# A change to a kernel

A Trainium2 kernel in raw Bass. Each change is traced through the code before it is run; then its result is given, and at the end why.

## The inputs

From the reference program:

~~~python
kernel_name = 'mk_decoder_preln_d1_seqx_r8_92bb44'
~~~

The reference program's inputs, by name, type and shape:

~~~text
x: float32 [8, 256, 256]
ctx_1024: float32 [8, 64, 128]
mask_BxS2_bf1: bool [8, 64]
L0_attn_weight_qkv: float32 [3072, 256]
L0_attn_weight_proj: float32 [256, 2048]
L0_xattn_Wq: float32 [256, 2048]
L0_xattn_Wk: float32 [128, 1024]
L0_xattn_Wv: float32 [128, 1024]
L0_xattn_Wo: float32 [2048, 256]
L0_ffn_gate_kernel: float32 [256, 8]
L0_ffn_w0_kernel: float32 [8, 256, 512]
L0_ffn_w1_kernel: float32 [8, 256, 512]
L0_ffn_wo_kernel: float32 [8, 512, 256]
~~~

## The kernel

This version passes the check below. Parts that the changes do not touch are left out, as marked.

~~~python
from contextlib import ExitStack
import concourse.bass as bass
from concourse import mybir
F32 = mybir.dt.float32
F32R = mybir.dt.float32r
BF16 = mybir.dt.bfloat16
I32 = mybir.dt.int32
U8 = mybir.dt.uint8
ALU = mybir.AluOpType
ACT = mybir.ActivationFunctionType
AX_X = mybir.AxisListType.X
P = 128
EPS = 1e-5
NEG = -1e30
BIG = 3e38
class Split:
    def __init__(self, hi, lo):
        self.hi, self.lo = hi, lo
    def __getitem__(self, at):
        return Split(self.hi[at], self.lo[at])
    def view(self, pattern, **sizes):
        return Split(self.hi.rearrange(pattern, **sizes), self.lo.rearrange(pattern, **sizes))
def mm3(pe, out, lhsT, rhs, first, last):
    pe.matmul(out, lhsT.hi, rhs.hi, start=first, stop=False, skip_group_check=True)
    pe.matmul(out, lhsT.hi, rhs.lo, start=False, stop=False, skip_group_check=True)
    return pe.matmul(out, lhsT.lo, rhs.hi, start=False, stop=last, skip_group_check=True)
class Uses:
    def __init__(self, first, body, quiet=()):
        self.full, self.freed, self.before = {}, {}, {}
        n, f, last = {}, {}, {}
        for part, steps in enumerate((first, body)):
            base_n, base_f = dict(n), dict(f)
            for name, bank in steps:
                key = (part, name)
                self.before[key] = last.get(bank)
                n[bank] = n.get(bank, 0) + 1
                f[bank] = f.get(bank, 0) + (name[0] not in quiet)
                self.full[key], self.freed[key] = n[bank], f[bank]
                last[bank] = name
            if part == 1:
                self.per_full = {b: n[b] - base_n.get(b, 0) for b in n}
                self.per_freed = {b: f[b] - base_f.get(b, 0) for b in f}
                self.last = last
        self.bank = {(part, name): bank for part, steps in enumerate((first, body)) for name, bank in steps}
    def count_full(self, p, name):
        if p is None:
            return self.full[0, name]
        return p * self.per_full[self.bank[1, name]] + self.full[1, name]
    def count_freed(self, p, name):
        if p is None:
            return self.freed[0, name]
        return p * self.per_freed[self.bank[1, name]] + self.freed[1, name]
    def bank_of(self, p, name):
        return self.bank[0 if p is None else 1, name]
class Common:
# ... lines 56 to 63 stand in the diff
    SCALE = float(D) ** -0.5
    UNITS = 2 * NH
    CW = P + 2 * P
    x_all, ident, bank = cm.x_all, cm.ident, cm.bank
    with ExitStack() as ctx:
        def sb(name, shape, dt=F32):
            return ctx.enter_context(nc.sbuf_tensor(name, shape, dt))
        def split(name, shape):
            return Split(sb(name + "_hi", shape, F32R), sb(name + "_lo", shape, F32R))
        def sem(name):
            return cm.sems.enter_context(nc.semaphore("a_" + name))
        causal = sb("causal", [P, CW])
        WqkvT = split("WqkvT", [P, HC, NR * D])
# ... lines 77 to 87 stand in the diff
        prob = sb("prob", [P, 3, CW])
        negmax = sb("negmax", [P, 4, 2])
        rowsum = sb("rowsum", [P, 4, 2])
        rinv = sb("rinv", [P, 4, 2])
        ln_stats = sb("ln_stats", [P, NT, 6])
        ln_mv = sb("ln_mv", [P, NT, 2])
# ... lines 94 to 106 stand in the diff
        half_made = sem("half_made")
        var_ready = sem("var_ready")
        rstd_ready = sem("rstd_ready")
        xn_ready = sem("xn_ready")
        masked_ready = sem("masked_ready")
        exp_done = sem("exp_done")
# ... lines 113 to 130 stand in the diff
        LAST = UNITS + 6
        for s in range(LAST):
            if s < UNITS:
                body.append((("scores", s), ("s0", "s1")[s % 2]))
# ... lines 135 to 144 left out
            if 0 <= s - 3 < UNITS:
                body.append((("pv", s - 3), None))
                h = (s - 3) // 2
                if (s - 3) % 2 == 1 and h >= NH - 2:
                    body.append((("o", h), ("o0", "o1")[h % 2]))
            if 22 <= s < 22 + TT:
                body.append((("next_xn", s - 22), None))
            more = {29: front[0:1], 30: front[1:2], UNITS: front[2:4], UNITS + 1: front[4:6], UNITS + 2: front[6:]}
# ... lines 153 to 165 stand in the diff
            with eng.Fori(0, PAIRS - 1) as p:
                for name, _ in body:
                    run(p, name)
            for name, _ in body:
                if not name[0].startswith("next"):
                    run(PAIRS - 1, name)
        with nc.Block() as block:
# ... lines 173 to 186 stand in the diff
                pool.memset(ident[:], 0.0).then_inc(ident_made, 1)
                pool.memset(causal[:], 0.0).then_inc(mask_made, 1)
                pool.wait_ge(ident_made, 1)
                pool.affine_select(out=ident[:], in_=ident[:], compare_op=ALU.not_equal, fill=1.0, base=0,
                                   pattern=[[-1, P]], channel_multiplier=1).then_inc(ident_made, 1)
                pool.wait_ge(mask_made, 1)
                for at in (0, 2 * P):
                    pool.affine_select(out=causal[:, at:at + P], in_=causal[:, at:at + P], compare_op=ALU.is_ge,
                                       fill=NEG, base=0, pattern=[[-1, P]], channel_multiplier=1)\
# ... lines 196 to 198 left out
                for i, at in enumerate((slice(0, TT), slice(TT, NT))):
                    pool.wait_ge(var_ready, i + 1)
                    pool.tensor_tensor(ln_rstd[:, at], ln_var[:, at], minus_half[:, at], ALU.pow)\
                        .then_inc(rstd_ready, 1)
# ... lines 203 to 212 left out
            @block.scalar
            def _(act):
                def high(p, name):
                    n = uses.bank_of(p, name)
# ... lines 217 to 224 stand in the diff
                    elif name[0] in ("q", "t", "v") or name[0] == "o" and name[1] >= NH - 2:
                        high(p, name)
                    elif name[0] == "scores":
                        s = name[1]
# ... lines 229 to 237 left out
            def _(dve):
                def low(p, name):
                    n = uses.bank_of(p, name)
                    dst, width = dst_of(name)
                    src = bank[n][:, 0:width]
                    if len(dst.lo.shape) == 3:
                        src = src.rearrange("p (a b) -> p a b", a=dst.lo.shape[1])
                    dve.wait_ge(half[n], uses.count_freed(p, name))
                    dve.tensor_tensor(dst.lo, src, dst.hi.bitcast(F32), ALU.subtract).then_inc(free[n], 1)
                def normalize(p, t):
                    xt = x_all[:, bass.ds(p * TT + t, 1), :].rearrange("p a k -> p (a k)")
                    mu = ln_mv[:, bass.ds(p * TT + t, 1), 0]
                    rs = ln_rstd[:, bass.ds(p * TT + t, 1)]
                    dve.tensor_scalar(xn[:, t, :], xt, mu, rs, ALU.subtract, ALU.mult).then_inc(xn_ready, 1)
# ... lines 252 to 254 left out
                def stats(t):
                    dve.bn_stats(ln_stats[:, t, :], x_all[:, t, :]).then_inc(stats_done, 1)
                def mean_and_variance(tiles):
# ... lines 258 to 260 left out
                    dve.wait_ge(stats_done, 2 * tiles[-1] + 2)
                    at = slice(tiles[0], tiles[-1] + 1)
                    dve.tensor_scalar(ln_var[:, at], ln_mv[:, at, 1], EPS, None, ALU.add).then_inc(var_ready, 1)
                dve.wait_ge(x_loaded, 16)
# ... lines 265 to 285 stand in the diff
                    if name[0] == "next":
                        low(p, name[1:])
                    elif name[0] == "next_xn":
                        if name[1] == 0:
                            dve.wait_ge(rstd_ready, 2)
# ... lines 291 to 293 left out
                    elif name[0] == "scores":
                        s = name[1]
                        n = uses.bank_of(p, name)
                        dve.wait_ge(full[n], uses.count_full(p, name))
# ... lines 298 to 307 left out
                    elif name[0] == "residual":
                        for j, n in enumerate(("y0", "y1")):
                            dve.wait_ge(full[n], p + 1)
                            xt = x_all[:, bass.ds(p * TT + 2 * j, 2), :]
# ... lines 312 to 317 left out
            def _(pe):
                def wait_free(p, name):
# ... lines 320 to 325 left out
                    else:
                        pe.wait_ge(free[n], uses.count_freed(p, name) - (name[0] != "scores"))
                def fill(p, name):
# ... lines 329 to 368 stand in the diff
                    what = name[0]
                    if what == "next":
                        if name == ("next", "xt", 0):
                            pe.wait_ge(xn_ready, p * TT + 2 * TT)
                        if name == ("next", "k", 0):
                            wait_copied(p, ("xt", 0))
                            wait_copied(p, ("xt", 1))
# ... lines 376 to 381 left out
                    elif what == "scores":
# ... lines 383 to 389 left out
                        if u == 0:
                            pe.wait_ge(free["q"], uses.count_freed(p, ("q", 1)) - 1)
                        mm3(pe, bank[n][:, 0:P], qT[:, h % 2, b * S:b * S + P], kT[:, g, b * S:b * S + P], True, True)
                        mm3(pe, bank[n][:, P:CW], qT[:, h % 2, b * S + P:b * S + S], kT[:, g, b * S:b * S + S],
                            True, True).then_inc(full[n], 1)
                    elif what == "t":
# ... lines 396 to 401 left out
                        ins.then_inc(full["t"], 1)
                    elif what == "pv":
# ... lines 404 to 417 left out
                        if b == 1:
                            ins.then_inc(full[n], 1)
                    elif what == "proj":
                        h = name[1]
                        wait_copied(p, ("o", h))
                        for t in range(TT):
# ... lines 424 to 427 left out
                            if h == NH - 1 and t % 2 == 1:
                                ins.then_inc(full[y], 1)
                passes(pe, run)
class Order:
    def __init__(self, first, body, final, passes):
        self.at, self.per = {}, {}
        count, last = self._number(0, first, {}, {})
        after, _ = self._number(1, body, count, last)
        for bank, c in after.items():
            self.per[bank] = tuple(b - a for a, b in zip(count.get(bank, (0, 0, 0)), c))
        start = {bank: tuple(a + passes * b for a, b in zip(count.get(bank, (0, 0, 0)), self.per[bank]))
                 for bank in after}
        self._number(2, final, start, last)
    def _number(self, part, steps, count, last):
        count, last = dict(count), dict(last)
        for name, bank, who in steps:
            a, b, c = count.get(bank, (0, 0, 0))
            count[bank] = (a + 1, b + (who == "both"), c + (who != ""))
            self.at[part, name] = (bank, count[bank], last.get(bank), who)
            last[bank] = name
        return count, last
    def _of(self, p, name):
        return self.at[0 if p is None else 2 if isinstance(p, int) else 1, name]
    def _count(self, p, name, which):
        bank, c, _, _ = self._of(p, name)
        return c[which] if p is None or isinstance(p, int) else p * self.per[bank][which] + c[which]
    def bank(self, p, name):
        return self._of(p, name)[0]
    def who(self, p, name):
        return self._of(p, name)[3]
    def full(self, p, name):
        return self._count(p, name, 0)
    def half(self, p, name):
        return self._count(p, name, 1)
    def free(self, p, name):
        return self._count(p, name, 2)
    def before(self, p, name):
        return self._of(p, name)[2]
# ... lines 466 to 473 stand in the diff
    HALF = NH // 2 * S2
    NJ = NH * S2 // P
    x_all, ident, bank = cm.x_all, cm.ident, cm.bank
    with ExitStack() as ctx:
        def sb(name, shape, dt=F32, at=ctx):
            return at.enter_context(nc.sbuf_tensor("b_" + name, shape, dt))
        def split(name, shape):
            return Split(sb(name + "_hi", shape, F32R), sb(name + "_lo", shape, F32R))
# ... lines 482 to 492 stand in the diff
        xnT = split("xnT", [P, HC, TP])
        M = split("M", [P, HC, 2, NH, S2])
        VW = split("VW", [P, NG, 2, HID])
        prob = sb("prob", [P, 2, NH * S2])
        pT = split("pT", [P, 2, NJ, P])
        rowmax = sb("rowmax", [P, 2, NH])
        rowsum = sb("rowsum", [P, 2, NH])
        rinv = sb("rinv", [P, 2, NH])
        ln_stats = sb("ln_stats", [P, TT, 6])
        ln_mv = sb("ln_mv", [P, 2, TT, 2])
# ... lines 503 to 519 stand in the diff
        ctx_masked = sem("ctx_masked")
        stats_done = sem("stats_done")
        var_ready = sem("var_ready")
        rstd_ready = sem("rstd_ready")
# ... lines 524 to 526 left out
        exp_done = sem("exp_done")
        sum_ready = sem("sum_ready")
        rinv_ready = sem("rinv_ready")
# ... lines 530 to 538 stand in the diff
        front += [(("v", i), ("s0", "s1")[i], "act") for i in range(2)]
        front += [(("m", i), rot[(i + 2) % 4], "both") for i in range(NH // 4 * HC)]
        def s_step(t):
# ... lines 542 to 548 left out
        def quiet(*name):
            return [(name, None, "")]
        nxt = [(("next",) + n, b, w) for n, b, w in front]
        body = (s_step(0) + vw_step((0, 1)) + s_step(1) + nxt[2:4] + quiet("next_ln", 0) + quiet("sum", 0)
                + vw_step((2, 3)) + quiet("move", 0) + vw_step((4, 5)) + quiet("sum", 1) + vw_step((6, 7))
# ... lines 554 to 569 stand in the diff
                return {"k": kT, "v": vT}[what][:, 4 * i:4 * i + 4, :], b.rearrange("p (g k) -> p g k", g=4)
            if what == "m":
                h, c = 4 * (i // HC), i % HC
                return (M[:, c, :, h:h + 4, :].view("p b h s -> p h b s"),
                        b.rearrange("p (h b s) -> p h b s", h=4, b=2))
            if what == "vw":
# ... lines 576 to 582 stand in the diff
                for name, _, _ in body:
                    run(p, name)
            for name, _, _ in body:
                if not name[0].startswith("next"):
                    run(PAIRS - 1, name)
# ... lines 588 to 596 stand in the diff
                        return
                    g0 = NG // 2 * name[1]
                    at = ("vw", g0 + 3)
                    sp.wait_ge(free[order.bank(p, at)], order.free(p, at))
# ... lines 601 to 608 left out
            def _(pool):
                pool.memset(minus_half[:], -0.5).then_inc(consts, 1)
                pool.memset(ones_bf[:], 1.0).then_inc(consts, 1)
                def power(count, slot):
                    pool.wait_ge(consts, 2)
                    pool.wait_ge(var_ready, count)
                    pool.tensor_tensor(ln_rstd[:, slot, :], ln_var[:], minus_half[:], ALU.pow).then_inc(rstd_ready, 1)
# ... lines 616 to 627 left out
            def _(act):
                def copy_out(p, name):
                    who = order.who(p, name)
                    if who in ("both", "act"):
                        n = order.bank(p, name)
                        dst, src = dst_of(name)
# ... lines 634 to 640 stand in the diff
                        copy_out(p, name[1:])
                    elif name[0] in ("vw", "t"):
                        copy_out(p, name)
# ... lines 644 to 650 left out
            def _(dve):
                def copy_out(p, name):
                    who = order.who(p, name)
                    n = order.bank(p, name)
                    if who == "both":
                        dst, src = dst_of(name)
                        dve.wait_ge(half[n], order.half(p, name))
                        dve.tensor_tensor(dst.lo, src, dst.hi.bitcast(F32), ALU.subtract).then_inc(free[n], 1)
                    elif who == "dve":
                        dst, src = dst_of(name)
                        dve.wait_ge(full[n], order.full(p, name))
                        dve.tensor_copy(dst, src).then_inc(free[n], 1)
# ... lines 663 to 673 left out
                def normalize(p, q):
                    dve.wait_ge(rstd_ready, q + 1)
                    for t in range(TT):
# ... lines 677 to 695 stand in the diff
                        copy_out(p, name[1:])
                    elif name[0] in ("vw", "t"):
                        copy_out(p, name)
# ... lines 699 to 702 left out
                    elif name[0] == "s" and name[2] == 1:
                        t = name[1]
                        heads = NH // 2
                        banks = [bank[order.bank(p, ("s", t, j))][:].rearrange("p (h s) -> p h s", s=S2)
                                 for j in range(2)]
                        for j in range(2):
                            n = order.bank(p, ("s", t, j))
                            dve.wait_ge(full[n], order.full(p, ("s", t, j)))
                            dve.tensor_reduce(rowmax[:, t % 2, j * heads:(j + 1) * heads], banks[j], AX_X, ALU.max)\
                                .then_inc(max_ready, 1)
                        if t >= 2:
                            for j in range(2):
                                n = order.bank(p, ("t", t - 2, j))
                                dve.wait_ge(full[n], order.full(p, ("t", t - 2, j)))
                        for j in range(2):
                            n = order.bank(p, ("s", t, j))
                            dve.wait_ge(max_ready, p * 2 * TT + (2 * t + j + 1))
                            dve.tensor_tensor(
                                prob[:, t % 2, j * HALF:(j + 1) * HALF].rearrange("p (h s) -> p h s", s=S2), banks[j],
                                rowmax[:, t % 2, j * heads:(j + 1) * heads].unsqueeze(2).to_broadcast([P, heads, S2]),
                                ALU.subtract).then_inc(shifted, 1)
# ... lines 724 to 730 left out
                    elif name[0] == "y":
                        t = name[1]
                        n = order.bank(p, name)
                        dve.wait_ge(full[n], order.full(p, name))
# ... lines 735 to 738 left out
            def _(pe):
                def wait_free(p, name):
# ... lines 741 to 750 left out
                    else:
                        pe.wait_ge(free[n], order.free(p, name) - (order.who(p, name) != ""))
                def wait_copied(p, name):
                    n = order.bank(p, name)
                    pe.wait_ge(free[n], order.free(p, name))
                def fill(p, name):
# ... lines 757 to 770 stand in the diff
                        w = {"k": wk, "v": wv}[what]
                        q = 0 if p is None else p + 1
                        for j in range(4):
                            g = 4 * i + j
                            ins = pe.matmul(bank[n][:, j * P:(j + 1) * P], w[:, g * D:(g + 1) * D],
                                            ctxT[:, bass.ds(q * KP, KP)], start=True, stop=True,
                                            skip_group_check=True)
                    elif what == "m":
                        for j in range(4):
                            h, c = 4 * (i // HC) + j, i % HC
                            ins = pe.matmul(bank[n][:, j * P:(j + 1) * P], WqT[:, h, c * P:(c + 1) * P],
                                            kT[:, h // 2, :], start=True, stop=True, skip_group_check=True)
                    elif what == "vw":
# ... lines 784 to 808 stand in the diff
                for name, _, _ in front:
                    needs(None, name)
                    fill(None, name)
                pe.wait_ge(wo_loaded, 16)
                def run(p, name):
                    what = name[0]
# ... lines 815 to 817 left out
                    elif what == "s":
                        t, j = name[1], name[2]
                        n = order.bank(p, name)
                        if t == 0 and j == 0:
                            for other, b, _ in front[-4:]:
                                pe.wait_ge(free[b], p * order.per[b][2] + order.free(None, other))
# ... lines 824 to 829 left out
                        pe.matmul(bank[n][:].rearrange("p (h s) -> p h s", s=S2), ones_bf[:, :], bias,
                                  start=False, stop=True, skip_group_check=True).then_inc(full[n], 1)
                    elif what == "vw":
                        fill(p, name)
                    elif what == "t":
# ... lines 835 to 838 left out
                        for i in range(4):
                            at = (4 * j + i) * P
                            ins = pe.transpose(bank[n][:, i * P:(i + 1) * P], prob[:, t % 2, at:at + P], ident[:])
                        ins.then_inc(full[n], 1)
                    elif what == "y":
# ... lines 844 to 854 left out
                        ins.then_inc(full[n], 1)
                passes(pe, run)
def feed_forward(nc, cm, gate, w0, w1, wo, xn_rows, y_rows, out):
    E, HID, MLP = w0.shape
    NT, HC = cm.NT, cm.HC
    MC = MLP // P
    GT = 4
    NG = NT // GT
    TOKENS = NT * P
# ... lines 864 to 866 left out
    x_all, ident, bank = cm.x_all, cm.ident, cm.bank
    H0_BANKS, H1_BANKS, XT_BANK, IT_BANK, Y_BANK = ("q", "t"), ("s0", "s1"), "o0", "o1", "y0"
    XN_BANKS, GATE_BANKS = ("s0", "s1", "o0", "o1"), ("y0", "y1")
    def sem(name):
        return cm.sems.enter_context(nc.semaphore("c_" + name))
    with ExitStack() as ctx:
        def sb(name, shape, dt=F32, scope=ctx):
            return scope.enter_context(nc.sbuf_tensor("f_" + name, shape, dt))
# ... lines 875 to 879 left out
        with ExitStack() as scope:
            got = sb("got", [P, 2, NT, HID], F32, scope)
        W = Split(sb("W_hi", [P, 2 * E, WN], F32R), sb("W_lo", [P, 2 * E, WN], F32R))
        with ExitStack() as scope:
            xnT = sb("xnT", [P, 2, HC, GT * P], F32, scope)
            logitsT = sb("logitsT", [E, 2, GT * P], F32, scope)
        Wo = sb("Wo", [P, E, MC, HID])
# ... lines 887 to 940 left out
        w_loaded = [sem("w_loaded%d" % i) for i in range(2 * E)]
        consts, stats_done, var_ready, rstd_ready = sem("consts"), sem("stats_done"), sem("var_ready"), sem("rstd_ready")
# ... lines 943 to 948 left out
        w_hi, w_lo_dve, xn_stored = sem("w_hi"), sem("w_lo_dve"), sem("xn_stored")
# ... lines 950 to 954 left out
        got_loaded = [sem("got_loaded%d" % i) for i in range(NG)]
# ... lines 956 to 978 left out
        def split_lo(eng, i, signal):
            eng.wait_ge(w_hi, i + 1)
            eng.tensor_tensor(W.lo[:, i, :], W.lo[:, i, :].bitcast(F32), W.hi[:, i, :].bitcast(F32), ALU.subtract)\
                .then_inc(signal, 1)
# ... lines 983 to 989 left out
        with nc.Block() as block:
# ... lines 991 to 1076 left out
                def split_hi(i):
                    act.wait_ge(w_loaded[i], 16)
                    act.activation(W.hi[:, i, :], W.lo[:, i, :].bitcast(F32), ACT.Copy).then_inc(w_hi, 1)
# ... lines 1080 to 1125 left out
            def _(dve):
# ... lines 1127 to 1135 left out
                def normalize(g):
                    dve.wait_ge(rstd_ready, g + 1)
                    for t in range(GT * g, GT * (g + 1)):
                        dve.tensor_scalar(xn[:, t, :], x_all[:, t, :], ln_mv[:, t, 0:1], ln_rstd[:, t:t + 1],
                                          ALU.subtract, ALU.mult).then_inc(xn_ready, 1)
# ... lines 1141 to 1227 left out
                dve.tensor_copy(found[:, 0:3, :], bank["s1"][:, 0:3 * TILES].rearrange("p (a j) -> p a j", a=3))\
# ... lines 1229 to 1283 left out
                for g in range(NG):
                    dve.wait_ge(got_loaded[g], 32)
                    for k in range(2):
                        if k == 1:
                            dve.wait_ge(added, (2 * g + 1) * GT)
                        for t in range(g * GT, (g + 1) * GT):
                            dve.scalar_tensor_tensor(x_all[:, t, :], got[:, k, t, :], weight[k][:, t:t + 1],
                                                     x_all[:, t, :], ALU.mult, ALU.add).then_inc(added, 1)
            @block.tensor
            def _(pe):
# ... lines 1294 to 1312 left out
                def transpose_logits(g):
                    pe.wait_ge(gate_copied, g + 1)
                    for t in range(GT):
                        at = (g * GT + t) * E
# ... lines 1317 to 1338 left out
                for t in range(NT):
                    ins = pe.matmul(bank["t"][:, 0:E], ones[:], taken[:, t, :], start=t == 0, stop=t == NT - 1,
                                    skip_group_check=True)
# ... lines 1342 to 1344 left out
                for n in range(2 * NT):
                    pe.matmul(bank["s1"][:, 0:3 * TILES], lane_hot[:, n, :],
                              tile_hot[:, n, :, :].rearrange("p a j -> p (a j)"), start=n == 0, stop=n == 2 * NT - 1,
                              skip_group_check=True)
# ... lines 1349 to 1352 left out
                def xt(q, j):
# ... lines 1354 to 1361 left out
                def hidden(q, j, e, half, banks, full):
# ... lines 1363 to 1366 left out
                    ins.then_inc(full, 1)
# ... lines 1368 to 1401 left out
def decoder_layer(nc, x, ctx_in, mask, w_qkv, w_proj, Wq, Wk, Wv, Wo, gate, w0, w1, wo, out):
    cm = Common()
    cm.x = x
    cm.B, cm.S, cm.HID = x.shape
    cm.HC = cm.HID // P
    cm.NT = cm.B * cm.S // P
    cm.PAIRS = cm.B // 2
    cm.TP = 2 * cm.S
    cm.TT = cm.TP // P
    with ExitStack() as ctx:
        cm.sems = ctx
        cm.bank = {n: ctx.enter_context(nc.psum_tensor("bank_" + n, [P, 512], F32))
                   for n in ("q", "t", "s0", "s1", "o0", "o1", "y0", "y1")}
        cm.x_all = ctx.enter_context(nc.sbuf_tensor("x_all", [P, cm.NT, cm.HID], F32))
        cm.ident = ctx.enter_context(nc.sbuf_tensor("ident", [P, P], F32))
        E, TOP_K, tokens = w0.shape[0], 2, cm.NT * P
# ... lines 1418 to 1448 stand in the diff
        if a.dtype.kind == "b":
            a = a.view(_np.uint8)
        arrays[f"in_{name}_dram"] = a
        args.append(nc.dram_tensor(f"in_{name}_dram", a.shape, _mybir.dt.from_np(a.dtype), kind="ExternalInput").ap())
    for i, (shape, dtype) in enumerate(_OUTS):
        dt = _mybir.dt.from_np(_np.dtype(dtype))
        args.append(nc.dram_tensor(f"out_{i}_dram", shape, dt, kind="ExternalOutput").ap())
# ... lines 1456 to 1458 left out
~~~

## The check

Each version is built for the chip and then run in the instruction-level simulator with its race detector on. The run must end, and the outputs must be finite and agree with the reference within bounds. A version can fail by a data race, a semaphore race, a deadlock, NaN or inf, wrong values, a read of memory that it has not written, or a refusal by the build. The simulator fills memory that was never written with NaN and refuses most reads of bytes that still belong to an earlier tile. The race detector takes semaphore waits and drains, with what follows from them, as order. Queue order serves between TensorE's matmuls and transposes, except in the row-tile case below; on another engine it does not order a compute instruction's write after an earlier compute instruction's read, whatever the distance. It also counts as data races, when nothing orders them, two engines on one PSUM bank and 32-partition quadrant, reads included; two matmuls from different row tiles of one tiling mode into one bank and quadrant; and two Pool instructions in which different Q7 cores both read or both write the same 16 partitions, the cores being counted from each operand's start partition. A wait on an engine's compute instruction covers its earlier compute instructions. Most reads of SBUF or PSUM bytes last written under another tensor's name are refused, padding included.

## Change 1, to the kernel above

~~~diff
--- before.py
+++ after.py
@@ -56,8 +56,8 @@
     pass
 def self_attention(nc, cm, w_qkv, w_proj):
     B, S, HID, NT, D, HC = cm.B, cm.S, cm.HID, cm.NT, P, cm.HC
-    NH = w_proj.shape[1] // D
-    NKV = (w_qkv.shape[0] // D - NH) // 2
+    NH = w_proj.shape[1]
+    NKV = (w_qkv.shape[2] // D - NH) // 2
     QPG = NH // NKV
     NR = NH + 2 * NKV
     PAIRS, TP, TT = cm.PAIRS, cm.TP, cm.TT
@@ -77,11 +77,11 @@
         WprojT = split("WprojT", [P, NH, HID])
         xn = sb("xn", [P, TT, HID])
         xnT = split("xnT", [P, HC, TP])
+        kT = split("kT", [P, NKV, TP])
+        qT = split("qT", [P, 2, TP])
         with ExitStack() as early:
-            stage_proj = early.enter_context(nc.sbuf_tensor("stage_proj", [P, 2, NH * D], F32))
-        kT = split("kT", [P, NKV, TP])
+            stage = early.enter_context(nc.sbuf_tensor("stage", [P, (NR * D * HC + NH * HID) // 1024, 1024], F32))
         v = split("v", [P, TT, NKV * D])
-        qT = split("qT", [P, 2, TP])
         oT = split("oT", [P, 2, TP])
         pT = split("pT", [P, 2, CW])
         masked = sb("masked", [P, 2, CW])
@@ -94,13 +94,20 @@
         ln_var = sb("ln_var", [P, NT])
         ln_rstd = sb("ln_rstd", [P, NT])
         minus_half = sb("minus_half", [P, NT])
-        W_PARTS = 3
+        K_AT, V_AT, Q_AT = 0, NKV * D, 2 * NKV * D
+        QKV_PARTS = [slice(at, at + NKV * D) for at in (K_AT, Q_AT, V_AT)] + \
+                    [slice(at, at + NKV * D) for at in range(Q_AT + NKV * D, NR * D, NKV * D)]
+        PROJ_PARTS = [slice(h, h + 4) for h in range(0, NH, 4)]
+        parts = [WqkvT[:, :, at] for at in QKV_PARTS] + [WprojT[:, at, :] for at in PROJ_PARTS]
+        W_PARTS = len(parts)
+        staged = [stage[:, i, :].rearrange("p (a b) -> p a b", a=part.hi.shape[1]) for i, part in enumerate(parts)]
         full = {n: sem("full_" + n) for n in bank}
         half = {n: sem("half_" + n) for n in bank}
         free = {n: sem("free_" + n) for n in bank}
         x_loaded = sem("x_loaded")
         x_rest_loaded = sem("x_rest_loaded")
-        w_loaded = [sem(f"w_loaded{i}") for i in range(W_PARTS + 1)]
+        w_loaded = [sem(f"w_loaded{i}") for i in range(W_PARTS)]
+        w_hi, w_lo = sem("w_hi"), sem("w_lo")
         ident_made = sem("ident_made")
         mask_made = sem("mask_made")
         stats_done = sem("stats_done")
@@ -113,18 +120,6 @@
         rinv_ready = sem("rinv_ready")
         prob_ready = sem("prob_ready")
         x_updated = sem("x_updated")
-        setup_banks = ("q", "t", "s0", "s1", "o0")
-        stage_qkv = cm.stage[:].rearrange("p (r k) -> p r k", k=HID)
-        fills = []
-        for r in range(0, NR, 4):
-            for c in range(HC):
-                fills.append((WqkvT[:, c, r * P:(r + 4) * P],
-                              [stage_qkv[:, r + i, c * P:(c + 1) * P] for i in range(4)]))
-        QKV_FILLS = len(fills)
-        for h in range(0, NH, 2):
-            fills.append((WprojT[:, h:h + 2, :],
-                          [stage_proj[:, i % 2, (h + i // 2) * P:(h + i // 2 + 1) * P] for i in range(4)]))
-        setup = [(("w", i), setup_banks[i % len(setup_banks)]) for i in range(len(fills))]
         front = ([(("xt", c), "q") for c in range(HC)] + [(("k", g), ("q", "o0")[g % 2]) for g in range(NKV)]
                  + [(("q", 0), "q")])
         body = []
@@ -153,13 +148,11 @@
             body += [(("next",) + name, b) for name, b in more.get(s, [])]
         body.append((("residual",), None))
         real = [(n, b) for n, b in body if b]
-        uses = Uses(setup + front, [((n[1:] if n[0] == "next" else n), b) for n, b in real], quiet=("scores",))
-        w_qkv_v = w_qkv.rearrange("(r p) k -> p r k", p=P)
-        w_proj_v = w_proj.rearrange("(j p) e -> p j e", p=P)
+        uses = Uses(front, [((n[1:] if n[0] == "next" else n), b) for n, b in real], quiet=("scores",))
         x_v = cm.x.rearrange("b (t p) k -> p (b t) k", p=P)
         def dst_of(name):
             what, i = name
-            return {"w": lambda: (fills[i][0], 512), "xt": lambda: (xnT[:, i, :], TP), "k": lambda: (kT[:, i, :], TP),
+            return {"xt": lambda: (xnT[:, i, :], TP), "k": lambda: (kT[:, i, :], TP),
                     "v": lambda: (v[:, i, :], NKV * D), "q": lambda: (qT[:, i % 2, :], TP),
                     "t": lambda: (pT[:, i % 2, :], CW), "o": lambda: (oT[:, i % 2, :], TP)}[what]()
         def passes(eng, run):
@@ -173,14 +166,10 @@
             @block.sync
             def _(sp):
                 sp.dma_start(x_all[:, 0:TT, :], x_v[:, 0:TT, :]).then_inc(x_loaded, 16)
-                part = NR // W_PARTS
-                for i in range(W_PARTS):
-                    at = slice(i * part, (i + 1) * part)
-                    sp.dma_start(stage_qkv[:, at, :], w_qkv_v[:, at, :]).then_inc(w_loaded[i], 16)
-                sp.dma_start(stage_proj[:], w_proj_v).then_inc(w_loaded[W_PARTS], 16)
+                views = [w_qkv[:, :, at] for at in QKV_PARTS] + [w_proj[:, at, :] for at in PROJ_PARTS]
+                for i, view in enumerate(views):
+                    sp.dma_start(staged[i], view).then_inc(w_loaded[i], 16)
                 sp.dma_start(x_all[:, TT:, :], x_v[:, TT:, :]).then_inc(x_rest_loaded, 16)
-                at = ("w", QKV_FILLS - 1)
-                sp.wait_ge(full[uses.bank_of(None, at)], uses.count_full(None, at))
                 cm.load_cross_inputs(sp)
             @block.gpsimd
             def _(pool):
@@ -217,8 +206,19 @@
                     dst, width = dst_of(name)
                     act.wait_ge(full[n], uses.count_full(p, name))
                     act.activation(dst.hi, bank[n][:, 0:width], ACT.Copy).then_inc(half[n], 1)
-                for name, _ in setup + front:
+                def split_hi(i):
+                    act.wait_ge(w_loaded[i], 16)
+                    act.activation(parts[i].hi, staged[i], ACT.Copy).then_inc(w_hi, 1)
+                split_hi(0)
+                split_hi(1)
+                for name, _ in front[:HC]:
                     high(None, name)
+                for i, (name, _) in enumerate(front[HC:]):
+                    high(None, name)
+                    if 2 + i < W_PARTS:
+                        split_hi(2 + i)
+                for i in range(2 + len(front) - HC, W_PARTS):
+                    split_hi(i)
                 def run(p, name):
                     if name[0] == "next":
                         high(p, name[1:])
@@ -265,21 +265,27 @@
                 for t in range(TT):
                     stats(t)
                 mean_and_variance(range(TT))
-                for i, (name, _) in enumerate(setup):
+                def split_lo(i):
+                    dve.wait_ge(w_hi, i + 1)
+                    dve.tensor_tensor(parts[i].lo, staged[i], parts[i].hi.bitcast(F32), ALU.subtract)\
+                        .then_inc(w_lo, 1)
+                dve.wait_ge(rstd_ready, 1)
+                for t in range(TT):
+                    normalize(0, t)
+                split_lo(0)
+                split_lo(1)
+                for name, _ in front[:HC]:
                     low(None, name)
-                    if i == 1:
-                        dve.wait_ge(rstd_ready, 1)
-                        for t in range(TT):
-                            normalize(0, t)
+                for i, (name, _) in enumerate(front[HC:]):
+                    low(None, name)
+                    if 2 + i < W_PARTS:
+                        split_lo(2 + i)
+                for i in range(2 + len(front) - HC, W_PARTS):
+                    split_lo(i)
+                dve.wait_ge(x_rest_loaded, 16)
                 others = list(range(TT, NT))
-                for i, (name, _) in enumerate(front):
-                    low(None, name)
-                    if i >= 1:
-                        if i == 1:
-                            dve.wait_ge(x_rest_loaded, 16)
-                        steps = len(front) - 1
-                        for t in others[(i - 1) * len(others) // steps:i * len(others) // steps]:
-                            stats(t)
+                for t in others:
+                    stats(t)
                 mean_and_variance(others)
                 dve.wait_ge(mask_made, 3)
                 def run(p, name):
@@ -329,40 +335,31 @@
                     what, i = name
                     n = uses.bank_of(p, name)
                     wait_free(p, name)
-                    if what == "w":
-                        for j, src in enumerate(fills[i][1]):
-                            ins = pe.transpose(bank[n][:, j * P:(j + 1) * P], src, ident[:])
-                    elif what == "xt":
+                    if what == "xt":
                         for t in range(TT):
                             ins = pe.transpose(bank[n][:, t * P:(t + 1) * P], xn[:, t, i * P:(i + 1) * P], ident[:])
                     elif what == "v":
                         for c in range(HC):
-                            wv = WqkvT.view("p c (g i d) -> p c g i d", g=NKV, d=D)[:, c, :, QPG + 1, :]
-                            ins = mm3(pe, bank[n][:].rearrange("p (g d) -> p g d", g=NKV),
-                                      xnT[:, c, i * P:(i + 1) * P], wv, c == 0, c == HC - 1)
+                            ins = mm3(pe, bank[n][:], xnT[:, c, i * P:(i + 1) * P], WqkvT[:, c, V_AT:Q_AT],
+                                      c == 0, c == HC - 1)
                     else:
-                        col = {"k": (i * (QPG + 2) + QPG) * D, "q": ((i // QPG) * (QPG + 2) + i % QPG) * D}[what]
+                        col = {"k": K_AT, "q": Q_AT}[what] + i * D
                         for c in range(HC):
                             ins = mm3(pe, bank[n][:], WqkvT[:, c, col:col + D], xnT[:, c, :], c == 0, c == HC - 1)
                     ins.then_inc(full[n], 1)
                 def wait_copied(p, name):
                     pe.wait_ge(free[uses.bank_of(p, name)], uses.count_freed(p, name))
                 pe.wait_ge(ident_made, 2)
-                for name, _ in setup:
-                    i = name[1]
-                    if i == QKV_FILLS:
-                        pe.wait_ge(w_loaded[W_PARTS], 16)
-                    elif i < QKV_FILLS and i % (QKV_FILLS // W_PARTS) == 0:
-                        pe.wait_ge(w_loaded[i // (QKV_FILLS // W_PARTS)], 16)
-                    fill(None, name)
-                for name, _ in setup[-len(setup_banks):]:
-                    wait_copied(None, name)
                 pe.wait_ge(xn_ready, TT)
                 for name, _ in front:
                     if name == ("k", 0):
                         wait_copied(None, ("xt", 0))
                         wait_copied(None, ("xt", 1))
+                        pe.wait_ge(w_lo, 1)
+                    if name == ("q", 0):
+                        pe.wait_ge(w_lo, 2)
                     fill(None, name)
+                pe.wait_ge(w_lo, W_PARTS)
                 for name, _ in front[HC:]:
                     wait_copied(None, name)
                 def run(p, name):
@@ -466,8 +463,8 @@
 def cross_attention(nc, cm, ctx_in, mask, Wq, Wk, Wv, Wo):
     HID, NT, HC, PAIRS, TP, TT, S = cm.HID, cm.NT, cm.HC, cm.PAIRS, cm.TP, cm.TT, cm.S
     D = P
-    S2, DV = ctx_in.shape[1:]
-    NH = Wq.shape[1] // D
+    S2 = mask.shape[1]
+    NH = Wq.shape[1]
     NG = Wk.shape[1] // D
     KP = 2 * S2
     SCALE = float(D) ** -0.5
@@ -482,11 +479,7 @@
         def sem(name):
             return cm.sems.enter_context(nc.semaphore("b_" + name))
         VWs = split("VWs", [P, NG, 2 * HID])
-        WqT = sb("WqT", [P, NH, HID])
-        wk = sb("wk", [P, NG * D])
-        wv = sb("wv", [P, NG * D])
         wo = sb("wo", [P, NH, HID])
-        ctxT = sb("ctxT", [P, PAIRS * KP])
         kT = sb("kT", [P, NG, KP])
         vT = sb("vT", [P, NG, KP])
         xn = sb("xn", [P, TT, HID])
@@ -503,17 +496,14 @@
         ln_var = sb("ln_var", [P, TT])
         ln_rstd = sb("ln_rstd", [P, 2, TT])
         minus_half = sb("minus_half", [P, TT])
-        mask_u8 = sb("mask_u8", [1, PAIRS * KP], U8)
         mask_bf = sb("mask_bf", [1, PAIRS * KP], BF16)
         bias_bf = sb("bias_bf", [1, PAIRS * KP], BF16)
         ones_bf = sb("ones_bf", [1, P], BF16)
-        keep = sb("keep", [P, PAIRS])
-        stage, ctx_sb = cm.Wq_staged, cm.ctx_staged
+        keep = sb("keep", [P, PAIRS * KP])
+        WqT, wk, wv, ctxT, keep_u8 = cm.WqT, cm.wk, cm.wv, cm.ctxT, cm.keep_u8
         full = {n: sem("full_" + n) for n in bank}
         half = {n: sem("half_" + n) for n in bank}
         free = {n: sem("free_" + n) for n in bank}
-        small_loaded = sem("small_loaded")
-        kv_loaded = sem("kv_loaded")
         wo_loaded = sem("wo_loaded")
         consts = sem("consts")
         mask_ready = sem("mask_ready")
@@ -530,9 +520,6 @@
         prob_ready = sem("prob_ready")
         VW_moved = sem("VW_moved")
         y_added = sem("y_added")
-        setup = [(("keep", 0), "y0", "dve")] + \
-                [(("w", i), ("q", "t", "s0", "s1")[i % 4], ("act", "dve")[i % 2]) for i in range(NH * HC // 4)] + \
-                [(("ctx", 0), "o0", "act")]
         rot = ("q", "t", "s0", "s1")
         front = [(("xt", c), ("q", "t")[c], "both") for c in range(HC)]
         front += [(("k", i), ("q", "t")[i], "act") for i in range(2)]
@@ -554,16 +541,12 @@
                 + quiet("move", 1) + nxt[4:6] + quiet("next_xn", 0) + t_step(0) + s_step(2) + t_step(1) + s_step(3)
                 + quiet("sum", 2) + y_step(0) + y_step(1) + nxt[0:2] + quiet("sum", 3)
                 + t_step(2) + nxt[6:8] + y_step(2) + nxt[8:11] + t_step(3) + nxt[11:] + y_step(3))
-        order = Order(setup + front, [((n[1:] if n[0] == "next" else n), b, w) for n, b, w in body if b],
+        order = Order(front, [((n[1:] if n[0] == "next" else n), b, w) for n, b, w in body if b],
                       [(n, b, w) for n, b, w in body if b and n[0] != "next"], PAIRS - 1)
         def dst_of(name):
             what, i = name[0], name[1]
             n = name_bank[name]
             b = bank[n][:]
-            if what == "w":
-                return WqT[:, 2 * i:2 * i + 2, :], b.rearrange("p (h k) -> p h k", h=2)
-            if what == "ctx":
-                return ctxT[:], b
             if what == "xt":
                 return xnT[:, i, :], b
             if what in ("k", "v"):
@@ -576,7 +559,7 @@
                 return VWs[:, i, :], b
             if what == "t":
                 return (pT[:, i % 2, 4 * name[2]:4 * name[2] + 4, :], b.rearrange("p (j q) -> p j q", j=4))
-        name_bank = {name: b for name, b, _ in setup + front}
+        name_bank = {name: b for name, b, _ in front}
         name_bank.update({(n[1:] if n[0] == "next" else n): b for n, b, _ in body if b})
         def passes(eng, run):
             with eng.Fori(0, PAIRS - 1) as p:
@@ -588,9 +571,6 @@
         with nc.Block() as block:
             @block.sync
             def _(sp):
-                sp.dma_start(mask_u8[:], mask.rearrange("(a b) s -> a (b s)", a=1)).then_inc(small_loaded, 16)
-                sp.dma_start(wk[:], Wk).then_inc(kv_loaded, 16)
-                sp.dma_start(wv[:], Wv).then_inc(kv_loaded, 16)
                 sp.dma_start(wo[:], Wo.rearrange("(h p) n -> p h n", p=P)).then_inc(wo_loaded, 16)
                 def run(p, name):
                     if name[0] != "move":
@@ -634,7 +614,7 @@
                         act.wait_ge(full[n], order.full(p, name))
                         act.activation(dst.hi if who == "both" else dst, src, ACT.Copy)\
                             .then_inc(half[n] if who == "both" else free[n], 1)
-                for name, _, _ in setup + front:
+                for name, _, _ in front:
                     copy_out(None, name)
                 def run(p, name):
                     if name[0] == "next":
@@ -677,19 +657,14 @@
                         dve.tensor_scalar(xn[:, t, :], tile(p, t), ln_mv[:, 0, t, 0:1], ln_rstd[:, 0, t:t + 1],
                                           ALU.subtract, ALU.mult).then_inc(xn_ready, 1)
                 layer_norm_stats(0, 0)
-                dve.wait_ge(small_loaded, 16)
-                dve.wait_ge(cm.ctx_loaded, 16)
-                dve.tensor_copy(mask_bf[:], mask_u8[:]).then_inc(mask_ready, 1)
-                dve.wait_ge(mask_ready, 1)
+                dve.wait_ge(cm.cross_loaded, 16 * 5)
+                dve.tensor_copy(keep[:], keep_u8[:]).then_inc(mask_ready, 1)
+                dve.tensor_copy(mask_bf[:], keep_u8[0:1, :]).then_inc(mask_ready, 1)
+                dve.wait_ge(mask_ready, 2)
+                dve.tensor_tensor(ctxT[:], ctxT[:], keep[:], ALU.mult).then_inc(ctx_masked, 1)
                 dve.tensor_scalar(bias_bf[:], mask_bf[:], -1.0, -NEG, ALU.add, ALU.mult).then_inc(mask_ready, 1)
-                dve.wait_ge(full["y0"], 1)
-                dve.tensor_copy(keep[:], bank["y0"][:, 0:PAIRS]).then_inc(free["y0"], 1)
-                dve.wait_ge(free["y0"], 1)
-                for p in range(PAIRS):
-                    dve.tensor_scalar(ctx_sb[:, p, :], ctx_sb[:, p, :], keep[:, p:p + 1], None, ALU.mult)\
-                        .then_inc(ctx_masked, 1)
                 normalize(0, 0)
-                for name, _, _ in setup[1:] + front:
+                for name, _, _ in front:
                     copy_out(None, name)
                 def run(p, name):
                     if name[0] == "next":
@@ -757,14 +732,7 @@
                     what, i = name[0], name[1]
                     n = order.bank(p, name)
                     wait_free(p, name)
-                    if what == "w":
-                        for j in range(4):
-                            h, c = 2 * i + j // 2, j % 2
-                            ins = pe.transpose(bank[n][:, j * P:(j + 1) * P], stage[:, c, h * P:(h + 1) * P], ident[:])
-                    elif what == "ctx":
-                        for j in range(PAIRS):
-                            ins = pe.transpose(bank[n][:, j * P:(j + 1) * P], ctx_sb[:, j, :], ident[:])
-                    elif what == "xt":
+                    if what == "xt":
                         for t in range(TT):
                             ins = pe.transpose(bank[n][:, t * P:(t + 1) * P], xn[:, t, i * P:(i + 1) * P], ident[:])
                     elif what in ("k", "v"):
@@ -784,25 +752,14 @@
                         ins = pe.matmul(bank[n][:], vT[:, i, :], wo[:, 2 * i:2 * i + 2, :].rearrange("p h n -> p (h n)"),
                                         start=True, stop=True, skip_group_check=True)
                     ins.then_inc(full[n], 1)
-                pe.wait_ge(mask_ready, 2)
+                pe.wait_ge(mask_ready, 3)
                 pe.wait_ge(consts, 2)
-                for p in range(PAIRS):
-                    ins = pe.matmul(bank["y0"][:, p:p + 1], mask_bf[:, p * KP:(p + 1) * KP], ones_bf[:, 0:1],
-                                    start=True, stop=True, skip_group_check=True)
-                ins.then_inc(full["y0"], 1)
-                pe.wait_ge(cm.wq_loaded, 16)
-                for name, _, _ in setup[1:]:
-                    if name[0] == "ctx":
-                        pe.wait_ge(ctx_masked, PAIRS)
-                    fill(None, name)
-                for name, _, _ in setup[-5:]:
-                    wait_copied(None, name)
                 def needs(p, name):
                     q = 0 if p is None else p + 1
                     if name == ("xt", 0):
                         pe.wait_ge(xn_ready, q * TT + TT)
                     if name == ("k", 0) and p is None:
-                        pe.wait_ge(kv_loaded, 32)
+                        pe.wait_ge(ctx_masked, 1)
                     if name == ("m", 0):
                         wait_copied(p, ("k", 0))
                         wait_copied(p, ("k", 1))
@@ -1418,31 +1375,48 @@
         tiles = TOP_K * cm.NT + E - 1
         xn_rows = nc.dram_tensor("xn_rows", [tokens, cm.HID], F32).ap()
         y_rows = nc.dram_tensor("y_rows", [TOP_K * tokens + tiles * P, cm.HID], F32).ap()
-        with ExitStack() as early:
-            cm.stage = early.enter_context(nc.sbuf_tensor("stage", [P, w_qkv.shape[0] // P * cm.HID], F32))
-            cm.wq_loaded, cm.ctx_loaded = ctx.enter_context(nc.semaphore("wq_loaded")), \
-                ctx.enter_context(nc.semaphore("ctx_loaded"))
-            wq_cols, ctx_cols = cm.HC * Wq.shape[1], cm.PAIRS * ctx_in.shape[2]
-            cm.Wq_staged = cm.stage[:, 0:wq_cols].rearrange("p (c n) -> p c n", c=cm.HC)
-            cm.ctx_staged = cm.stage[:, wq_cols:wq_cols + ctx_cols].rearrange("p (a d) -> p a d", a=cm.PAIRS)
+        cross_width = cm.PAIRS * 2 * mask.shape[1]
+        with ExitStack() as cross:
+            def sb(name, shape, dt=F32):
+                return cross.enter_context(nc.sbuf_tensor(name, shape, dt))
+            cm.WqT = sb("WqT", [P, Wq.shape[1], cm.HID])
+            cm.wk, cm.wv = sb("wk", [P, Wk.shape[1]]), sb("wv", [P, Wv.shape[1]])
+            cm.ctxT = sb("ctxT", [P, cross_width])
+            cm.keep_u8 = sb("keep_u8", [P, cross_width], U8)
+            cm.cross_loaded = ctx.enter_context(nc.semaphore("cross_loaded"))
             def load_cross_inputs(eng):
-                eng.dma_start(cm.Wq_staged, Wq.rearrange("(c p) n -> p c n", p=P)).then_inc(cm.wq_loaded, 16)
-                eng.dma_start(cm.ctx_staged, ctx_in.rearrange("(p b) s d -> (b s) p d", b=2))\
-                    .then_inc(cm.ctx_loaded, 16)
+                for to, of in ((cm.WqT[:], Wq), (cm.wk[:], Wk), (cm.wv[:], Wv), (cm.ctxT[:], ctx_in),
+                               (cm.keep_u8[:], mask.rearrange("(a b) s -> a (b s)", a=1).to_broadcast([P, cross_width]))):
+                    eng.dma_start(to, of).then_inc(cm.cross_loaded, 16)
             cm.load_cross_inputs = load_cross_inputs
             self_attention(nc, cm, w_qkv, w_proj)
-        cross_attention(nc, cm, ctx_in, mask, Wq, Wk, Wv, Wo)
+            cross_attention(nc, cm, ctx_in, mask, Wq, Wk, Wv, Wo)
         feed_forward(nc, cm, gate, w0, w1, wo, xn_rows, y_rows, out)
 _INS = ['x', 'ctx_1024', 'mask_BxS2_bf1', 'L0_attn_weight_qkv', 'L0_attn_weight_proj', 'L0_xattn_Wq', 'L0_xattn_Wk',
         'L0_xattn_Wv', 'L0_xattn_Wo', 'L0_ffn_gate_kernel', 'L0_ffn_w0_kernel', 'L0_ffn_w1_kernel',
         'L0_ffn_wo_kernel']
 _OUTS = [((8, 256, 256), 'float32')]
+def laid_out(inputs):
+    import numpy as np
+    got = {name: np.asarray(inputs[name]) for name in _INS}
+    b, s, hid = got["x"].shape
+    proj = got["L0_attn_weight_proj"]
+    heads = proj.shape[1] // P
+    groups = (got["L0_attn_weight_qkv"].shape[0] // P - heads) // 2
+    by_group = got["L0_attn_weight_qkv"].T.reshape(hid // P, P, groups, -1, P).transpose(1, 0, 2, 3, 4)
+    q, k, v = by_group[:, :, :, :-2], by_group[:, :, :, -2], by_group[:, :, :, -1]
+    got["L0_attn_weight_qkv"] = np.concatenate([a.reshape(P, hid // P, -1) for a in (k, v, q)], axis=2)
+    got["L0_attn_weight_proj"] = proj.T.reshape(heads, P, hid).transpose(1, 0, 2)
+    got["L0_xattn_Wq"] = got["L0_xattn_Wq"].T.reshape(-1, P, hid).transpose(1, 0, 2)
+    got["ctx_1024"] = got["ctx_1024"].reshape(-1, P).T
+    return got
 def kernel(**inputs):
     import numpy as _np
     import concourse.bacc as _bacc
     from concourse import mybir as _mybir
     from concourse.bass_utils import run_bass_kernel_spmd as _run
     nc = _bacc.Bacc("TRN2", target_bir_lowering=False, num_devices=1)
+    inputs = laid_out(inputs)
     arrays, args = {}, []
     for name in _INS:
         a = _np.ascontiguousarray(inputs[name])
~~~

### Trace

1. Hunks in order.
 - Shapes: `NH` and `NKV` come from pre-laid-out weights.
 - SBUF: `kT` and `qT` move above the `early` scope, which now holds `stage`.
 - Parts: `QKV_PARTS`, `PROJ_PARTS`, `staged`, `w_loaded[i]`, `w_hi` and `w_lo` arrive; the `setup` fills go.
 - `Uses` and `dst_of` lose "w". Sync loads ten parts and then the cross inputs, with no `full` wait.
 - ACT and DVE gain `split_hi` and `split_lo`; PE loses its weight transposes and waits on `w_lo`.
 - Cross attention takes `WqT`, `wk`, `wv`, `ctxT` and `keep_u8` from `cm`; its `setup`, `keep` matmul and ctx transposes go.
 - `decoder_layer` allocates those tensors in the `cross` scope; `laid_out` reorders inputs on the host.

2. Sizes. x is (8, 256, 256), so HC=2, NT=16, PAIRS=4, TP=512, TT=4. The weights give NH=2048/128=16, so UNITS=32, and NKV=(3072/128-16)/2=4; the `front` slices, which end at `front[6:]`, agree with NKV=4. NR=24, QPG=4, NR*D=3072. Cross has KP=128 (four pairs fill a 512 bank), S2=64, NG=8.

3. Does `laid_out` agree with the readers? qkv.T reshapes to (2,128,4,6,128) and transposes to [p,c,g,i,d]; the last two i are k and v, as the old columns QPG and QPG+1 were. Concatenated as (k,v,q), they sit at 0, 512 and 1024, matching `K_AT`, `V_AT`, `Q_AT`. Query head i at `Q_AT + i*D` is g*4+i, as before. proj.T as [p, head, hid] equals the old transposes. Wq gives [p, h, hid], the old `WqT[:, 2i:2i+2, :]`. ctx as [d, (b s)] equals the old transposed ctx. All closed by the reshapes.

4. Do the part counts match? QKV parts: K, Q 1024:1536, V, then 1536, 2048, 2560: six. Proj parts: four. W_PARTS=10; `stage` has (6144+4096)//1024 = 10 rows. Part views are [P,2,512] or [P,4,256], 1024 each. ACT does 0 and 1, then 2 to 6 after the five names of `front[HC:]`, then `range(7, 10)`; DVE the same.

5. Can the split chain lock? ACT does split 0, 1, then waits for xt 0. DVE normalizes first, does low splits 0 and 1 after `w_hi` 1 and 2, then low xt. PE starts xt after `xn_ready` 4, and k 0 after `w_lo` 1, which needs only DVE's first split. At a middle trip, DVE's `split_lo(2)` needs `w_hi` 3, which ACT gives after high k 0, whose half DVE has already consumed. The last, split 9, depends on DMA 9 alone. q 0 waits `w_lo` 2, and part 1 holds query heads 0 to 3. The chain completes. The `wait_free` lines for banks with no predecessor are left out, so nothing is claimed of them.

6. Are the split operands legal? ACT reads F32 SBUF and writes F32R; DVE subtracts two SBUF inputs that both start at partition 0. Legal, with no quadrant hazard.

7. Cross inputs. Five DMAs each add 16 to `cross_loaded`; DVE waits 80, the whole total, so no partial count can satisfy it. `mask_ready` goes 1, 2 (waited), 3 (bias). PE waits 3, which implies the loads; `ctx_masked` 1 precedes k 0. `ctxT` in place uses identical access patterns. The destinations live through both layers, so the dropped `full` wait guarded only the old shared `stage`.

8. Space in self attention, bytes per partition: x_all 16384, ident 512, cross inputs 27136, causal 1536, WqkvT 49152, WprojT 32768, xn 4096, xnT 8192, kT 16384, qT 8192: 164352. `stage` adds 40960, giving 205312, under about 208 KiB. Cross: 27136 + 16896 + VWs 32768 + wo 16384 + kT and vT 8192 + xn 4096 + xnT 8192 + M 32768 + VW 32768 + prob 8192 + pT 16384 + keep 2048 + bf16 rows 2304 + small 608 = 208736. It fits.

9. What lies under `stage` once `early` closes? The `with ExitStack() as early:` body holds only the allocation, so the following tensors take its bytes. That they do is visible from space: 164352 + 40960 + the 39200 summed below is 244512, above even the 229376 of active SBUF. A build that fits must therefore overlay. In order, from stage offset 0:
 - v hi and lo 16384; oT 8192 → 24576; pT 6144 → 30720; masked 3072 → 33792; prob 4608 → 38400.
 - negmax, rowsum, rinv 32 each → 38496.
 - ln_stats 384 → 38880; ln_mv 128 → 39008; ln_var, ln_rstd, minus_half 64 each → 39200.
 Stage row 9 covers 36864 to 40960. Every tensor down to `minus_half` thus lies inside `stage`, and the LN ones lie inside row 9. Modest alignment would not move them all out.

10. Are v, oT, pT, masked, prob written only after `stage` is dead? They belong to the body. PE passes `pe.wait_ge(w_lo, W_PARTS)` before it, and the copies wait on PE's `full`. That group closes.

11. Are the LN tensors? DVE runs `dve.wait_ge(x_loaded, 16)`, then `dve.bn_stats(ln_stats[:, t, :], ...)` and `mean_and_variance(range(TT))`, before any `split_lo`. Pool writes `ln_rstd` after `var_ready`, and reads `minus_half` there. Sync issues `sp.dma_start(staged[9], view)` with no wait on any of them; its only signal, `w_loaded[9]`, is awaited by ACT in `split_hi(9)`. Nothing orders that DMA's write of bytes 36864 to 40960 against DVE's writes and reads of `ln_stats` and `ln_mv`, or Pool's write of `ln_rstd`. `x_loaded` covers only the earlier x DMA, and the Trainium skill says DMAs through the same engines are not ordered by their queue.

12. Did the earlier layout have this? `stage_proj` was 2*2048*4 = 16384 bytes, and `kT`, exactly 16384 bytes too, took its bytes, so its LN tensors stood clear. Moving `kT` and `qT` up protected those two but put the LN tensors under the staging area.

13. Weighing. The unordered DMA write of stage row 9 against the early LN accesses is present on every schedule. Consequences behind it are corrupted statistics, corrupted weights for heads 13 and 14, or a read of bytes written under another name; each needs the overlapping accesses first. Forecast: the race detector reports the conflict between the staging DMA and the layer-norm tensors. A foreign-bytes read refusal is the nearest alternative.

Verdict before the run: it fails with a data race (chance of passing: 6 in 100).

### Result

The version failed with a data race.

~~~text
RaceCondition: Single-core race (core 0)
WRITE(stage) without proper synchronization with prior op READ(ln_stats) which is DVE instruction #5, but this WRITE is only synchronized with DVE instructions through #0. The current op is SDMA packets on HWDGE queue of SP (qSPDynamicHW) engines 0,1,2,3,4,5,6,7,8,9,10,11,12,13,14,15 (#10 on engine 0).
Prior Instruction I-1084 : DVE BNStatsAggregate wait:S[a_stats_done]>=4 out=[dt.float32@ln_mv_set:[[32, 128], [1, 2]]] in=[dt.float32@ln_stats_set:[[96, 128], [1, 6]]]  update:S[a_stats_done]++1
Current Instruction I-62 :  SP DMACopy out=[dt.float32@stage_set+9216:[[10240, 128], [1, 1024]]] in=[dt.float32@in_L0_attn_weight_proj_dram_set+3072:[[4096, 128], [1, 1024]]] queue=qSPDynamicHW mode=Copy oob_is_err=True cce_op=AluOpType.bypass single_packet=False ant_dge_precooked=True  update:S[a_w_loaded9]+=16
~~~

## Trying a fix

Step 11 found this. `stage_set+9216` is row 9, byte 36864; I-62 loads it, signalling `a_w_loaded9`. I-1084, DVE #5, reads `ln_stats` beneath it, and I-62 is ordered only through DVE #0. Allocating all five layer-norm tensors before `early` separates the bytes without delaying the DMA.

~~~diff
--- before.py
+++ after.py
@@ -80,4 +80,9 @@
         kT = split("kT", [P, NKV, TP])
         qT = split("qT", [P, 2, TP])
+        ln_stats = sb("ln_stats", [P, NT, 6])
+        ln_mv = sb("ln_mv", [P, NT, 2])
+        ln_var = sb("ln_var", [P, NT])
+        ln_rstd = sb("ln_rstd", [P, NT])
+        minus_half = sb("minus_half", [P, NT])
         with ExitStack() as early:
             stage = early.enter_context(nc.sbuf_tensor("stage", [P, (NR * D * HC + NH * HID) // 1024, 1024], F32))
@@ -90,9 +95,4 @@
         rowsum = sb("rowsum", [P, 4, 2])
         rinv = sb("rinv", [P, 4, 2])
-        ln_stats = sb("ln_stats", [P, NT, 6])
-        ln_mv = sb("ln_mv", [P, NT, 2])
-        ln_var = sb("ln_var", [P, NT])
-        ln_rstd = sb("ln_rstd", [P, NT])
-        minus_half = sb("minus_half", [P, NT])
         K_AT, V_AT, Q_AT = 0, NKV * D, 2 * NKV * D
         QKV_PARTS = [slice(at, at + NKV * D) for at in (K_AT, Q_AT, V_AT)] + \
~~~

The five tensors take 704 bytes before `stage`, whose end moves to 206016, below about 208 KiB. What remains beneath it ends at 38496 and is used in the body, after PE has waited for all ten `w_lo` increments. No count changes. The left-out `wait_free` branch for a bank without a predecessor, and other left-out waits that relied on the removed setup, are the remaining risk; the first race may have hidden one. Chance of passing: 85 in 100.

The patched version passed the check.

The pass confirms the new placement and, with it, that 206016 bytes fit; the patched version was not run on a chip. It cures the fault: the five layer-norm tensors no longer share bytes with `stage`, and the DMA gains no wait. Nothing of the change is given up except 704 bytes of reuse. The risk named for left-out waits did not show in this run. The end of `prob`, and `negmax`, `rowsum` and `rinv`, still reuse row 9.

## Why change 1 failed

Reused bytes need an order between the old owner's accesses and the new one's. This rule comes from the check and the message; before the change, the layer-norm tensors lay clear of staging. A chip would be at risk too: the Trainium skill's DMA page says that a DMA's semaphore wait happens on the issuing sequencer, and Sync waits on none of DVE's work. Corrupted values on a chip are not shown.

The trace in hindsight. The forecast was right, and by the right cause: steps 9 and 11 decided it.

Step 5 is false in "The last, split 9, depends on DMA 9 alone". On ACT it also sits behind the `high(None, name)` copies, which wait on PE, and DVE's half waits for `w_hi` 10; the chain still completes.

The patched version settles the open doubt in the simulator: the `wait_free` lines left out in step 5. Of step 11's conflicts, the message shows only the one with the `ln_stats` read; by the code, `ln_mv` and `ln_rstd` were as unordered, and the patched version moves both clear of `stage`.

To carry over. When a staging buffer's scope closes at its allocation and the buffer grows or its neighbours are reordered, lay out in bytes the tensors that reuse it, and check that each one's accesses are ordered with the staging: either the first waits for the staging DMA and its readers, or the DMA waits for the last, whose values are then no longer needed. Where neither holds, give the tensor bytes of its own.
